# A change to a kernel

A Trainium2 kernel in raw Bass for eight cores. Each change is traced through the code before it is run; then its result is given, and at the end why.

## The inputs

From the reference program:

~~~python
kernel_name = 'mk_seq_preln_d1_jaxref_1024_e77b6c'
~~~

The reference program's inputs, by name, type and shape, before any split over the cores:

~~~text
L0_attn_x: float32 [8, 4096, 1024]
L0_attn_norm_weight: float32 [1024]
L0_attn_w_qkv: float32 [384, 1024]
L0_attn_temperature: float32 [8, 1, 1]
L0_attn_w_out: float32 [1024, 128]
L0_ffn_W_Q: float32 [1024, 1024]
L0_ffn_W_K: float32 [1024, 1024]
L0_ffn_W_O: float32 [1024, 1024]
L0_ffn_W_inv: float32 [1024, 1024]
L0_ffn_V_fwd: float32 [8, 1024, 64]
L0_ffn_W_fwd: float32 [8, 1024, 64]
L0_ffn_U_fwd: float32 [8, 1024, 64]
L0_ffn_b_fwd: float32 [8, 1024]
L0_ffn_V_inv: float32 [8, 1024, 64]
L0_ffn_W_inv_exp: float32 [8, 1024, 64]
L0_ffn_U_inv: float32 [8, 1024, 64]
L0_ffn_b_inv: float32 [8, 1024]
L0_ffn_router_w1: float32 [1024, 1024]
L0_ffn_router_b1: float32 [1024]
L0_ffn_router_w2: float32 [8, 1024]
L0_ffn_router_b2: float32 [8]
L0_ffn_alpha_bi: float32 []
L0_ffn_expert_bias: float32 [8]
~~~

## The kernel

This version passes the check below. Parts that the changes do not touch are left out, as marked.

~~~python
import numpy as np
import concourse.bass as bass
import concourse.mybir as mybir
from concourse.bass_utils import run_bass_kernel_spmd
F32 = mybir.dt.float32
BF16 = mybir.dt.bfloat16
AF = mybir.ActivationFunctionType
ALU = mybir.AluOpType
AX = mybir.AxisListType
D = 1024
T = 4096
NCH = 8
HEADS = 8
KEXP = 8
KR = 512
TILE = 512
NT = T // TILE
EPS_LN = 1e-5
EPS_RMS = 1e-6
def _pack_cm(m):
    r, c = m.shape
    return np.ascontiguousarray(
        m.reshape(r // 128, 128, c).transpose(1, 0, 2).reshape(128, -1))
def _pack_halves(m):
    p = _pack_cm(m).reshape(128, NCH, 2, 512)
    return np.ascontiguousarray(p.transpose(0, 2, 1, 3).reshape(128, -1))
def _tiles(xb):
    return np.ascontiguousarray(
        xb.reshape(NT, TILE, NCH, 128).transpose(0, 3, 2, 1).reshape(NT * 128, NCH * TILE))
def _host_prep(inp):
# ... lines 31 to 58 left out
    for name, key in (("r2b", "router_b2"), ("eb", "expert_bias")):
        col = np.zeros((128, 1), dtype=np.float32)
        col[0:16, 0] = np.tile(g["L0_ffn_" + key].reshape(8), 2)
# ... lines 62 to 87 left out
FOLD = {"UO": 0, "hF": 16, "M": 32, "vF": 48, "hI": 56, "vI": 72, "C": 80, "BF": 88, "BI": 96, "end": 104}
def _pieces():
    order = []
    for t in range(NT):
        order += [("x", t, 0), ("x", t, 1)]
    for q in (0, 2):
        order += [("U", q), ("U", q + 1), ("WOT", q), ("WOT", q + 1)]
    order += [("R1T", q) for q in range(2)]
    order += [("WQ", q) for q in range(4)]
    order += [("R1T", q) for q in range(2, 4)]
    return {p: i for i, p in enumerate(order)}
PIECE = _pieces()
def rch(ap_, c, w=TILE):
    return ap_[:, c * w:(c + 1) * w]
PROJ_AT = [(), (0,), (1, 2), (), (3,), (4, 5), (6, 7), ()]
def _vorder():
    order = []
    for s in range(NT):
        for k in range(NCH):
            if s + 1 < NT:
                order += [(s + 1, "proj", p) for p in PROJ_AT[k]]
        if s >= 1:
            order += [(s - 1, "out", k) for k in range(NCH)]
        for k in range(NCH):
            order += [(s, "yw", k), (s, "xv", k)]
    order += [(NT - 1, "out", k) for k in range(4)]
    return {g: i for i, g in enumerate(order)}
VSLOT = _vorder()
END_BANKS = (0, 1, 2, 7)
def vslot(s, what, k):
    return VSLOT[(s, what, k)]
def build_program():
    nc = bass.Bass("TRN2", target_bir_lowering=False)
    dx = nc.dram_tensor("xT", [NT * 128, NCH * TILE], F32, kind="ExternalInput").ap()
    dout = nc.dram_tensor("outT", [NT * 128, NCH * TILE], F32, kind="ExternalOutput").ap()
    dwts = nc.dram_tensor("wts_by_expert", [NT - 1, 16, TILE], BF16).ap()
# ... lines 124 to 135 left out
    ]:
        dw[name] = nc.dram_tensor(name, shape, F32, kind="ExternalInput").ap()
    def sb(name, shape, dtype):
        return nc.alloc_sbuf_tensor(name, shape, dtype).ap()
# ... lines 140 to 143 left out
    R1Tb = nc.alloc_sbuf_tensor("R1Tb", [128, NCH * D], BF16)
    Bfi = R1Tb.ap()
    R1Tb = R1Tb.ap()
    BF, BI = Bfi[:, 0:NCH * KR], Bfi[:, NCH * KR:2 * NCH * KR]
    UO = sb("UO", [128, NCH * D], BF16)
# ... lines 149 to 155 left out
    m2b = sb("m2b", [128, TILE], F32)
    varb = sb("varb", [128, TILE], F32)
    ssb0 = sb("ssb0", [128, TILE], F32)
# ... lines 159 to 162 left out
    negid = sb("negid", [128, 128], BF16)
    invd = sb("invd", [128, 128], BF16)
# ... lines 165 to 188 left out
    sumM = sb("sumM", [128, 8], F32)
# ... lines 190 to 192 left out
    SBUF_TOP = 229344
    base = (nc._sbuf_addr_for_side("left") + 31) // 32 * 32
    KB = 1024
    def at(name, shape, dtype, off):
        size = int(np.prod(shape[1:])) * mybir.dt.size(dtype)
        assert base + off + size <= SBUF_TOP, (name, base + off + size - SBUF_TOP)
        return nc.alloc_sbuf_tensor_at(name, shape, dtype, offset=base + off).ap()
    Ub = at("Ub", [128, NCH * D], BF16, 0)
    WINTb = at("WINTb", [128, NCH * D], BF16, 0)
    WINb = at("WINb", [128, NCH * D], BF16, 0)
    WOTb = at("WOTb", [128, NCH * D], BF16, 16 * KB)
    Vfb = at("Vfb", [128, NCH * KR], BF16, 16 * KB)
    Wiyb = at("Wiyb", [128, NCH * KR], BF16, 16 * KB)
    Vixb = at("Vixb", [128, NCH * KR], BF16, 24 * KB)
    Wfb = at("Wfb", [128, NCH * KR], BF16, 24 * KB)
    WQb = at("WQb", [128, NCH * D], BF16, 32 * KB)
    WKb = at("WKb", [128, NCH * D], BF16, 32 * KB)
# ... lines 210 to 218 left out
    nsqj = at("nsqj", [128, TILE], BF16, 94 * KB)
    ssb = [ssb0, at("ssb1", [128, TILE], F32, 95 * KB)]
    woutb = at("woutb", [128, D], BF16, 100 * KB)
    simsb = at("simsb", [128, 128], F32, 51 * KB)
    colsb = at("colsb", [128, 128], F32, 52 * KB)
    Ab = at("Ab", [128, 128], BF16, 53 * KB)
    ybuf = [at("ybuf0", [128, NCH * TILE], F32, 64 * KB),
            at("ybuf1", [128, NCH * TILE], F32, 0),
            at("ybuf2", [128, NCH * TILE], F32, 16 * KB)]
    cumS = at("cumS", [128, NCH * TILE], F32, 32 * KB)
    P2 = at("P2", [128, NCH * TILE], BF16, 48 * KB)
    yn = [at("yn0", [128, NCH * TILE], BF16, 88 * KB), at("yn1", [128, NCH * TILE], BF16, 56 * KB)]
    ysq0 = at("ysq0", [128, NCH * TILE], BF16, 80 * KB)
    hsb = [at(f"hsb{i}", [128, TILE], BF16, (80 + i if i < 6 else 94 + i) * KB) for i in range(8)]
    lgsb = at("lgsb", [128, TILE], F32, 46 * KB)
    accM = at("accM", [128, TILE], F32, 86 * KB)
    hiM = at("hiM", [128, TILE], BF16, 96 * KB)
    loM = at("loM", [128, TILE], BF16, 97 * KB)
    hiS = at("hiS", [128, TILE], BF16, 98 * KB)
    loS = at("loS", [128, TILE], BF16, 99 * KB)
    bank = [nc.alloc_psum_tensor(f"pb{i}", [128, 512], F32).ap() for i in range(8)]
    bank16 = [x.bitcast(BF16) for x in bank]
    names = (
        "ld_wqkv0", "ld_wqkv1", "ld_gamma", "ld_temp", "ld_mask", "ld_identf", "ld_r1b", "ld_r2b", "ld_eb",
        "ld_alpha", "ld_alpha16", "ld_nvinv", "ld_identb", "ld_wout", "ld_R2", "ld_sel", "ld_Esel", "ld_bT",
        "ld_WINT", "ld_Vf", "ld_Vix", "ld_WIN", "ld_Wiy",
        "ld_WK", "ld_Wf", "st_in0", "st_in1", "st_in2", "st_in3", "st_in4", "st_in5", "st_cast", "y_in0", "y_in1", "y_in2", "out_st",
        "consts", "wq_gv", "wq_ga", "wq_mean", "wq_c", "a_msq", "a_sq", "a_sqv", "a_m2", "a_var", "a_ln", "a_s",
        "a_qkv", "a_ev", "a_tr", "a_trs", "a_gram", "a_nsq",
        "eth", "n_sum", "n_sqrt", "n_max", "n_rec", "n_scl", "t_rk", "rk_row", "t_col", "colsb",
        "s_scale", "s_mask", "s_max", "s_exp", "s_sum", "s_rec", "s_A", "t_wat", "wat",
        "t_bO", "bO", "bias2", "fold_mm", "fold_a", "fold_v", "proj0", "res0",
        "cast", "sq", "sumM", "sumS", "hiM", "hiS", "splitM", "splitS", "negm", "msq", "negm_sb", "m2",
        "var", "ln", "rstd", "cen", "norm", "h_mm", "gelu", "lg_mm", "lg_ev", "lt", "smax", "ssub", "sexp",
        "ssum", "srec", "snv", "wprod", "wts", "wt", "wfm", "w_out", "w_in", "wmul", "e_mm", "e_ev", "v_mm", "v_ev", "carry",
    )
    S = {n: nc.alloc_semaphore(n) for n in names}
    def tensor_program(e):
        def column_sums(t_bank, lhs, src, done):
            for c in range(NCH):
                i = e.matmul(bank[t_bank], lhs, rch(src, c), start=(c == 0), stop=(c == NCH - 1))
            i.then_inc(done, 1)
        def cast(*piece):
            e.wait_ge(S["st_cast"], PIECE[piece] + 1)
        def a_stats(t, h):
            b = t % 2
            if t >= 2 and h == 0:
                e.wait_ge(S["a_var"], t - 1)
            e.wait_ge(S["a_sq"], 2 * t + h + 1)
            cast("x", t, h)
            for c in range(4 * h, 4 * h + 4):
                if c == 5:
                    e.wait_ge(S["a_sqv"], t + 1)
                e.matmul(bank[b][0:64, :], negid[:, 0:64], rch(x16[t % 3], c), start=(c == 0),
                         stop=(c == NCH - 1), tile_position=(0, 0))
                i = e.matmul(bank[b][64:128, :], invd[:, 0:64], rch(xsq, c), start=(c == 0),
                             stop=(c == NCH - 1), tile_position=(0, 64))
            i.then_inc(S["a_msq"], 1)
        def a_qkv(t, oc, h):
            g = 3 * t + oc
            cast("x", t, h)
            if g >= 4 and h == 0:
                e.wait_ge(S["a_ev"], g - 3)
            for c in range(4 * h, 4 * h + 4):
                if g == 0:
                    e.wait_ge(S["wq_c"], c + 1)
                i = e.matmul(bank[2 + g % 4], wqc[:, c * 384 + oc * 128:c * 384 + (oc + 1) * 128],
                             rch(x16[t % 3], c), start=(c == 0), stop=(c == NCH - 1))
            if h == 1:
                i.then_inc(S["a_qkv"], 1)
        def a_transpose(t):
            e.wait_ge(S["a_ev"], 3 * t + 2)
            if t >= 1:
                e.wait_ge(S["a_trs"], t)
            for k in range(4):
                e.transpose(bank16[6][:, k * 256:k * 256 + 128],
                            qk[t % 2][:, k * 128:(k + 1) * 128], identb)
                i = e.transpose(bank16[6][:, k * 256 + 128:k * 256 + 256],
                                qk[t % 2][:, TILE + k * 128:TILE + (k + 1) * 128], identb)
            i.then_inc(S["a_tr"], 1)
        def a_gram(t):
            e.wait_ge(S["a_trs"], t + 1)
            for k in range(4):
                i = e.matmul(bank[7][:, 0:128], trs[t % 2][:, k * 256:k * 256 + 128],
                             trs[t % 2][:, k * 256 + 128:k * 256 + 256],
                             start=(t == 0 and k == 0), stop=(t == NT - 1 and k == 3))
            i.then_inc(S["a_gram"], 1)
        e.wait_ge(S["consts"], 1)
        for c in range(NCH):
            e.wait_ge(S["wq_gv" if c < 6 else "wq_ga"], c % 6 + 1)
            i = e.matmul(bank[7][:, 0:384], invd, wqc[:, c * 384:(c + 1) * 384], start=(c == 0),
                         stop=(c == NCH - 1))
# ... lines 311 to 336 left out
        a_transpose(NT - 1)
        def fold_group(g, lhs, lw, lo, rhs, rw, ro):
            if g >= 4:
                e.wait_ge(S["fold_a" if g % 2 == 0 else "fold_v"], (g - 4) // 2 + 1)
            for c in range(NCH):
                i = e.matmul(bank[g % 4], lhs[:, c * lw + lo:c * lw + lo + 128],
                             rhs[:, c * rw + ro:c * rw + ro + 512] if rw < D else
                             rhs.rearrange("p (q c n) -> p q c n", q=4, c=NCH)[:, ro // 256:ro // 256 + 2, c, :],
                             start=(c == 0), stop=(c == NCH - 1))
            i.then_inc(S["fold_mm"], 1)
        def fold_wide(name, k0, k1, lhs, rhs):
            for k in range(k0, k1):
                if name == "M":
                    fold_group(FOLD[name] + k, lhs, D, (k % 8) * 128, rhs, D, (k // 8) * 512)
                elif name == "hF":
                    if k in (0, 2, 4, 6):
                        cast("WQ", k // 2)
                    fold_group(FOLD[name] + k, lhs, 256, (k % 8) // 2 * 2048 + (k % 2) * 128, rhs, 512,
                               (k // 8) * 4096)
                elif name == "UO":
                    fold_group(FOLD[name] + k, lhs, 512, (k % 8) // 4 * 4096 + (k % 4) * 128,
                               rhs, 512, (k // 8) * 4096)
                else:
                    fold_group(FOLD[name] + k, lhs, D, (k % 8) * 128, rhs, 512, (k // 8) * 4096)
        def fold_narrow(name, lhs, rhs):
            for k in range(NCH):
                if name == "vF":
                    fold_group(FOLD[name] + k, lhs, 256, k // 2 * 2048 + (k % 2) * 128, rhs, KR, 0)
                else:
                    fold_group(FOLD[name] + k, lhs, D, k * 128, rhs, KR, 0)
        e.wait_ge(S["a_var"], NT)
        cast("WOT", 1)
        fold_wide("UO", 0, 1, Ub, WOTb)
        a_gram(NT - 1)
        fold_wide("UO", 1, 4, Ub, WOTb)
        cast("U", 3)
        fold_wide("UO", 4, 6, Ub, WOTb)
        e.wait_ge(S["n_rec"], 1)
        e.wait_ge(S["ld_identf"], 16)
        e.wait_ge(S["a_ev"], 3 * NT)
        e.transpose(bank[4][0:1, 0:128], rqk[:, 1:2], identf).then_inc(S["t_rk"], 1)
        fold_wide("UO", 6, 8, Ub, WOTb)
        cast("WOT", 3)
        fold_wide("UO", 8, 10, Ub, WOTb)
        e.wait_ge(S["rk_row"], 1)
        e.matmul(bank[5][:, 0:128], ones1F, rkrow, start=True, stop=True).then_inc(S["t_col"], 1)
        fold_wide("UO", 10, 16, Ub, WOTb)
        e.wait_ge(S["ld_bT"], 16)
        e.wait_ge(S["colsb"], 1)
        for half in range(2):
            for c in range(NCH):
                for j in range(4):
                    i = e.matmul(bank[4][32 * j:32 * j + 32, half * 128:(half + 1) * 128],
                                 bTb[:, c * 32:(c + 1) * 32],
                                 WOTb[:, half * 4096 + c * 512 + j * 128:half * 4096 + c * 512 + (j + 1) * 128],
                                 start=(c == 0), stop=(c == NCH - 1), tile_position=(0, 32 * j))
        i.then_inc(S["t_bO"], 1)
        fold_wide("hF", 0, 2, WQb, R1Tb)
        e.wait_ge(S["s_A"], 1)
        e.wait_ge(S["ld_wout"], 16)
        for half in range(2):
            e.matmul(bank[6 + half], Ab, woutb[:, half * 512:(half + 1) * 512], start=True,
                     stop=True).then_inc(S["t_wat"], 1)
        fold_wide("hF", 2, 6, WQb, R1Tb)
        e.wait_ge(S["wat"], 2)
        e.wait_ge(S["bO"], 1)
        for oc in range(NCH):
            if oc >= 2:
                e.wait_ge(S["res0"], oc - 1)
            e.matmul(bank[4 + oc % 2], WATb[:, oc * 128:(oc + 1) * 128], vfm[:, 0:TILE], start=True,
                     stop=True).then_inc(S["proj0"], 1)
            if oc == 2:
                cast("R1T", 3)
            fold_wide("hF", 6 + oc, 7 + oc, WQb, R1Tb)
        fold_wide("hF", 14, 16, WQb, R1Tb)
        e.wait_ge(S["ld_WINT"], 16)
        fold_wide("M", 0, 16, WINTb, WQb)
        e.wait_ge(S["cast"], NCH)
        column_sums(6, negid, yn[0], S["negm"])
        e.wait_ge(S["sq"], NCH)
        column_sums(7, invd, ysq0, S["msq"])
        e.wait_ge(S["ld_Vf"], 16)
        fold_narrow("vF", WQb, Vfb)
        e.wait_ge(S["fold_a"], FOLD["vF"] // 2)
        e.wait_ge(S["fold_v"], FOLD["vF"] // 2)
        fold_wide("hI", 0, 16, Mb, R1Tb)
        e.wait_ge(S["ld_Vix"], 16)
        fold_narrow("vI", Mb, Vixb)
        e.wait_ge(S["ld_WIN"], 16)
        e.wait_ge(S["ld_Wiy"], 16)
        fold_narrow("C", WINb, Wiyb)
        e.wait_ge(S["ld_WK"], 16)
        e.wait_ge(S["ld_Wf"], 16)
        fold_narrow("BF", WKb, Wfb)
        e.wait_ge(S["fold_a"], FOLD["BF"] // 2)
        e.wait_ge(S["fold_v"], FOLD["BF"] // 2)
        fold_narrow("BI", WKb, Cb)
        def v_bank(g):
            if g >= 4:
                e.wait_ge(S["v_ev"], g - 3)
            return 3 + g % 4
        def h_group(s, br, jc):
            n = 16 * s + (8 if br else 0) + jc
            if n >= 2:
                e.wait_ge(S["gelu"], n - 1)
            w = AhI if br else AhF
            for c in range(NCH):
                i = e.matmul(bank[n % 2], w[:, c * D + jc * 128:c * D + (jc + 1) * 128],
                             rch(yn[s % 2], c), start=(c == 0), stop=(c == NCH - 1))
            i.then_inc(S["h_mm"], 1)
        def logits(s, b):
            e.wait_ge(S["gelu"], 16 * s + 4 * b + 4)
            if b == 0 and s >= 1:
                e.wait_ge(S["wfm"], s)
            for j in range(4):
                k = 4 * b + j
                i = e.matmul(bank[2][32 * j:32 * j + 32, :], rch(R2b, k, 32), hsb[k % 8],
                             start=(b == 0), stop=(b == 3), tile_position=(0, 32 * j))
            i.then_inc(S["lg_mm"], 1)
        def proj(s, oc):
            k = v_bank(vslot(s, "proj", oc))
            e.matmul(bank[k], WATb[:, oc * 128:(oc + 1) * 128], vfm[:, s * TILE:(s + 1) * TILE],
                     start=True, stop=True).then_inc(S["v_mm"], 1)
        def mean(s):
            e.wait_ge(S["splitM"], s)
            e.wait_ge(S["var"], s)
            e.matmul(bank[7], negid, hiM, start=True, stop=False)
            e.matmul(bank[7], negid, loM, start=False, stop=True).then_inc(S["negm"], 1)
        def squares(s):
            e.wait_ge(S["splitS"], s)
            e.wait_ge(S["negm_sb"], s)
            e.matmul(bank[7], invd, hiS, start=True, stop=False)
            e.matmul(bank[7], invd, loS, start=False, stop=True).then_inc(S["msq"], 1)
        def branch_mm(s, what, kc):
            k = v_bank(vslot(s, what, kc))
            wide = (BF, BI) if what == "yw" else (AvF, AvI)
            w = wide[kc // 4]
            for c in range(NCH):
                i = e.matmul(bank[k], w[:, c * KR + (kc % 4) * 128:c * KR + (kc % 4 + 1) * 128],
                             rch(yn[s % 2], c), start=(c == 0), stop=(c == NCH - 1))
            i.then_inc(S["v_mm"], 1)
        def end_bank(g):
            if g >= 4:
                e.wait_ge(S["e_ev"], g - 3)
            return bank[END_BANKS[g % 4]]
        def end_spread(i):
            for j in range(4):
                e.matmul(end_bank(4 * i + j), Eselb[32 * j:32 * j + 32, i * 128:(i + 1) * 128],
                         wfm[32 * j:32 * j + 32, :], start=True, stop=True,
                         tile_position=(32 * j, 0)).then_inc(S["e_mm"], 1)
        def end_out(dst, dc, k0, k1, start, stop):
            for kc in range(k0, k1):
                if dc == 0:
                    e.wait_ge(S["e_ev"], kc + 1)
                i = e.matmul(dst, UO[:, kc * D + dc * 128:kc * D + (dc + 1) * 128], rch(P2, kc),
                             start=(start and kc == k0), stop=(stop and kc == k1 - 1))
            return i
        def end_bias(dst, dc, start, stop):
            j = dc % 4
            return e.matmul(dst, bO[32 * j:32 * j + 32, (dc // 4) * 128:(dc // 4 + 1) * 128],
                            wfm[32 * j:32 * j + 32, :], start=start, stop=stop, tile_position=(32 * j, 0))
        def out_group(s, dc):
            k = v_bank(vslot(s, "out", dc))
            for kc in range(NCH):
                if dc == 0:
                    e.wait_ge(S["wmul"], NCH * s + kc + 1)
                e.matmul(bank[k], UO[:, kc * D + dc * 128:kc * D + (dc + 1) * 128], rch(P2, kc),
                         start=(kc == 0), stop=False)
        def out_bias(s, i):
            for j in range(4):
                k = 3 + vslot(s, "out", 4 * i + j) % 4
                e.matmul(bank[k], bO[32 * j:32 * j + 32, i * 128:(i + 1) * 128], wfm[32 * j:32 * j + 32, :],
                         start=False, stop=True, tile_position=(32 * j, 0)).then_inc(S["v_mm"], 1)
        def logits_by_token(s):
            e.wait_ge(S["lg_ev"], s + 1)
            for k in range(4):
                i = e.matmul(bank[2][:, k * 16:(k + 1) * 16], lgsb[:, k * 128:(k + 1) * 128], selS,
                             start=True, stop=True)
            i.then_inc(S["lt"], 1)
        def weights_by_expert(s):
            e.wait_ge(S["wts"], s + 1)
            for k in range(4):
                i = e.transpose(bank16[2][:, k * 128:(k + 1) * 128],
                                wts4[:, k * 128:(k + 1) * 128], identb)
            i.then_inc(S["wt"], 1)
# ... lines 522 to 524 left out
        for s in range(NT):
            more, last = s + 1 < NT, s + 1 == NT
            e.wait_ge(S["norm"], NCH * (s + 1))
            for jc in range(NCH):
                if s == 0 and jc < 2:
                    e.wait_ge(S["fold_a" if jc == 0 else "fold_v"], FOLD["end"] // 2 - 1)
                h_group(s, 0, jc)
                if s == 0 and jc == 1:
                    e.wait_ge(S["fold_a"], FOLD["end"] // 2)
                    e.wait_ge(S["fold_v"], FOLD["end"] // 2)
                if more:
                    for k in PROJ_AT[jc]:
# ... lines 537 to 553 left out
            for kc in range(NCH):
# ... lines 555 to 562 left out
                if last and kc == 5:
                    e.wait_ge(S["wfm"], NT)
                    e.wait_ge(S["gelu"], 16 * NT)
                    e.wait_ge(S["var"], NT)
                    end_spread(0)
        end_spread(1)
# ... lines 569 to 572 left out
        for dc in range(4):
            end_bias(bank[3 + vslot(NT - 1, "out", dc) % 4], dc, False, True).then_inc(S["v_mm"], 1)
        for dc in range(4, 8):
            end_bias(end_bank(4 + dc), dc, True, False)
        for dc in range(4, 8):
            end_out(bank[END_BANKS[dc % 4]], dc, 0, 8, False, True).then_inc(S["e_mm"], 1)
    def vector_program(e):
        for ap_, val in ((negid, -1.0 / 1024.0), (invd, 1.0 / 1024.0), (ones1F, 1.0), (onesCol, 1.0),
# ... lines 581 to 583 left out
        def a_sq_tail(t):
            part = slice(5 * TILE, NCH * TILE)
            if t == 0:
                e.wait_ge(S["st_in1"], 16)
                e.tensor_mul(xsq[:, part], stage[1][:, 512:2048], stage[1][:, 512:2048]).then_inc(S["a_sqv"], 1)
                return
            e.wait_ge(S["st_cast"], PIECE[("x", t, 1)] + 1)
            e.wait_ge(S["a_msq"], 2 * t)
            e.tensor_mul(xsq[:, part], x16[t % 3][:, part], x16[t % 3][:, part]).then_inc(S["a_sqv"], 1)
        e.wait_ge(S["ld_gamma"], 16)
        e.wait_ge(S["ld_wqkv0"], 16)
# ... lines 595 to 604 left out
        def a_var(t):
            e.wait_ge(S["a_msq"], 2 * t + 2)
            e.wait_ge(S["a_m2"], t + 1)
            if t >= 1:
                e.wait_ge(S["a_ln"], t)
            e.tensor_sub(varb[64:128, :], bank[t % 2][64:128, :], m2b[64:128, :]).then_inc(S["a_var"], 1)
        def a_qkv(t):
            e.wait_ge(S["a_s"], 2 * (t + 1))
            for oc in range(3):
                g = 3 * t + oc
                e.wait_ge(S["a_qkv"], g + 1)
                if oc < 2 and t >= 2:
                    e.wait_ge(S["a_tr"], t - 1)
                    e.wait_ge(S["a_nsq"], 2 * (t - 2) + oc + 1)
                dst = vfm[:, t * TILE:(t + 1) * TILE] if oc == 2 else rch(qk[t % 2], oc)
                e.tensor_mul(dst, bank[2 + g % 4], ssb[t % 2]).then_inc(S["a_ev"], 1)
        def a_trs(t):
            e.wait_ge(S["a_tr"], t + 1)
            if t >= 2:
                e.wait_ge(S["a_gram"], t - 1)
            e.tensor_copy(trs[t % 2], bank16[6]).then_inc(S["a_trs"], 1)
# ... lines 626 to 638 left out
            a_qkv(t)
        a_trs(NT - 1)
        def fold_ev(g):
            e.wait_ge(S["fold_mm"], g + 1)
            if g < FOLD["hF"] and g % 8 >= 4:
                e.wait_ge(S["ld_alpha"], 16)
                e.tensor_scalar_mul(fold_dst(g), bank[g % 4], alphaS).then_inc(S["fold_v"], 1)
            else:
                e.tensor_copy(fold_dst(g), bank[g % 4]).then_inc(S["fold_v"], 1)
        e.wait_ge(S["a_nsq"], 2 * NT)
        e.reduce_sum(sqn, nqk.rearrange("p (s t) -> p s t", s=2), AX.X).then_inc(S["n_sum"], 1)
        e.wait_ge(S["n_sqrt"], 1)
        e.tensor_scalar_max(rqk, rqk, 1e-12).then_inc(S["n_max"], 1)
        e.wait_ge(S["n_max"], 1)
        e.reciprocal(rqk, rqk).then_inc(S["n_rec"], 1)
        e.wait_ge(S["n_rec"], 1)
        e.wait_ge(S["eth"], 1)
        e.tensor_mul(sclq, rqk[:, 0:1], ethS).then_inc(S["n_scl"], 1)
        for g in (1, 3, 5, 7, 9):
            fold_ev(g)
        e.wait_ge(S["colsb"], 1)
        e.wait_ge(S["n_scl"], 1)
# ... lines 661 to 666 left out
        e.wait_ge(S["s_mask"], 1)
        e.reduce_max(smx1, simsb, AX.X, negate=True).then_inc(S["s_max"], 1)
        fold_ev(11)
        e.wait_ge(S["s_exp"], 1)
        e.reduce_sum(smx2, simsb, AX.X).then_inc(S["s_sum"], 1)
        e.wait_ge(S["s_sum"], 1)
        e.reciprocal(smx2, smx2).then_inc(S["s_rec"], 1)
# ... lines 674 to 677 left out
        for half in range(2):
            e.wait_ge(S["t_wat"], half + 1)
            e.tensor_copy(WATb[:, half * 512:(half + 1) * 512],
                          bank[6 + half]).then_inc(S["wat"], 1)
        e.wait_ge(S["ld_r2b"], 16)
        e.wait_ge(S["ld_eb"], 16)
        e.tensor_add(bias2, r2bS, ebS).then_inc(S["bias2"], 1)
        fold_ev(19)
        fold_ev(21)
        e.wait_ge(S["y_in0"], 16)
        for oc in range(NCH):
            e.wait_ge(S["proj0"], oc + 1)
            e.tensor_add(rch(ybuf[0], oc), rch(ybuf[0], oc), bank[4 + oc % 2]).then_inc(S["res0"], 1)
            if oc % 2 == 1:
                fold_ev(22 + oc)
        for g in range(31, 49, 2):
            fold_ev(g)
        e.wait_ge(S["msq"], 1)
        e.wait_ge(S["m2"], 1)
        e.tensor_sub(varb, bank[7], m2b).then_inc(S["var"], 1)
        def centre(s, c):
            e.tensor_add(rch(yn[s % 2], c), rch(ybuf[s % 3], c), bank[6]).then_inc(S["cen"], 1)
        def normalise(s, c):
            e.wait_ge(S["cen"], NCH * s + c + 1)
            e.tensor_mul(rch(yn[s % 2], c), rch(yn[s % 2], c), ssb0).then_inc(S["norm"], 1)
        for c in range(NCH):
            fold_ev(49 + 2 * c)
            centre(0, c)
        e.wait_ge(S["rstd"], 1)
        for c in range(NCH):
            fold_ev(65 + 2 * c)
            normalise(0, c)
        for g in range(81, FOLD["end"], 2):
            fold_ev(g)
        def residual(s, oc):
            g = vslot(s, "proj", oc)
            e.wait_ge(S["v_mm"], g + 1)
            y = rch(ybuf[s % 3], oc)
            e.tensor_add(y, y, bank[3 + g % 4]).then_inc(S["v_ev"], 1)
        def scan(s, kc):
            g = vslot(s, "yw", kc)
            n = NCH * s + kc
            e.wait_ge(S["v_mm"], g + 1)
# ... lines 721 to 723 left out
            e.tensor_tensor_scan(rch(cumS, kc), onesCol.broadcast_to([128, TILE]), bank[3 + g % 4],
                                 carry[:, kc:kc + 1] if s > 0 else 0.0, ALU.mult,
                                 ALU.add).then_inc(S["v_ev"], 1)
            e.wait_ge(S["v_ev"], g + 1)
            e.tensor_copy(carry[:, kc:kc + 1],
                          rch(cumS, kc)[:, TILE - 1:TILE]).then_inc(S["carry"], 1)
        def product(s, kc):
            g = vslot(s, "xv", kc)
            e.wait_ge(S["v_mm"], g + 1)
            e.wait_ge(S["carry"], NCH * s + kc + 1)
            e.tensor_mul(rch(cumS, kc), rch(cumS, kc), bank[3 + g % 4]).then_inc(S["v_ev"], 1)
        def weighted(s, kc):
            e.wait_ge(S["w_in"], 32 * (s + 1))
            e.wait_ge(S["v_ev"], vslot(s, "xv", kc) + 1)
            e.tensor_mul(rch(P2, kc), rch(cumS, kc), rch(P2, kc)).then_inc(S["wmul"], 1)
        def end_weighted(kc):
            e.wait_ge(S["e_mm"], kc + 1)
            e.wait_ge(S["v_ev"], vslot(NT - 1, "xv", kc) + 1)
            e.tensor_mul(rch(P2, kc), rch(cumS, kc), bank[END_BANKS[kc % 4]]).then_inc(S["e_ev"], 1)
        w8 = wts.rearrange("p (g e) -> p g e", e=8)
        def softmax_front(s):
            src = bank[2][:, 0:64].rearrange("p (g e) -> p g e", e=8)
            e.wait_ge(S["lt"], s + 1)
            e.reduce_max(smxM, src, AX.X, negate=True).then_inc(S["smax"], 1)
            e.wait_ge(S["smax"], s + 1)
            e.tensor_add(w8, src, smxM.unsqueeze(2).broadcast_to([128, 8, 8])).then_inc(S["ssub"], 1)
        def softmax_back(s):
            e.wait_ge(S["sexp"], s + 1)
            e.reduce_sum(sumM, w8, AX.X).then_inc(S["ssum"], 1)
            e.wait_ge(S["ssum"], s + 1)
            e.reciprocal(sumM, sumM).then_inc(S["srec"], 1)
            e.wait_ge(S["srec"], s + 1)
            e.tensor_mul(smxQ, nvinvS[:, s * 8:(s + 1) * 8], sumM).then_inc(S["snv"], 1)
            e.wait_ge(S["snv"], s + 1)
            e.tensor_mul(w8, w8, smxQ.unsqueeze(2).broadcast_to([128, 8, 8])).then_inc(S["wprod"], 1)
            e.wait_ge(S["wprod"], s + 1)
            e.wait_ge(S["wt"], s)
            e.tensor_copy(wts4.rearrange("p (k c e) -> p k c e", k=4, c=4)[:, :, :, 0:16],
                          wts.rearrange("p (k e) -> p k e", k=4).unsqueeze(2).broadcast_to(
                              [128, 4, 4, 16])).then_inc(S["wts"], 1)
        def add_squares(s, half):
            e.wait_ge(S["sq"], NCH * (s + 1))
            e.wait_ge(S["ln"], s)
            part = slice(half * 256, (half + 1) * 256)
            e.reduce_sum(varb[:, part], yn[s % 2].rearrange("p (c t) -> p t c", c=NCH)[:, part, :],
                         AX.X).then_inc(S["sumS"], 1)
        def split_squares(s):
            e.wait_ge(S["sumS"], 2 * s)
            e.wait_ge(S["msq"], s)
            e.tensor_copy(hiS, varb).then_inc(S["hiS"], 1)
            e.wait_ge(S["hiS"], s)
            e.tensor_sub(loS, varb, hiS).then_inc(S["splitS"], 1)
        def variance(s):
            e.wait_ge(S["msq"], s + 1)
            e.wait_ge(S["m2"], s + 1)
            e.wait_ge(S["splitS"], s)
            e.tensor_sub(varb, bank[7], m2b).then_inc(S["var"], 1)
        def output(s, dc):
            g = vslot(s, "out", dc)
            e.wait_ge(S["v_mm"], g + 1)
            y = rch(ybuf[s % 3], dc)
            e.tensor_add(y, y, bank[3 + g % 4]).then_inc(S["v_ev"], 1)
        e.wait_ge(S["ld_nvinv"], 16)
        e.wait_ge(S["bias2"], 1)
        for s in range(NT):
            more, last = s + 1 < NT, s + 1 == NT
# ... lines 790 to 827 left out
    def fold_dst(g):
        for name, dst, wide in (("BI", BI, False), ("BF", BF, False), ("C", Cb, False),
                                ("vI", AvI, False), ("hI", AhI, True), ("vF", AvF, False),
                                ("M", Mb, True), ("hF", AhF, True), ("UO", UO, True)):
            if g >= FOLD[name]:
                k = g - FOLD[name]
                return rch(dst, 2 * (k % 8) + k // 8 if wide else k)
    def scalar_program(e):
        def a_sq(t, h):
            part = slice(h * 2048, 2048 + h * 512)
            if t == 0:
                e.wait_ge(S[f"st_in{h}"], 16)
                e.activation(xsq[:, part], stage[h][:, 0:2048 - h * 1536], AF.Square).then_inc(S["a_sq"], 1)
                return
            e.wait_ge(S["st_cast"], PIECE[("x", t, h)] + 1)
            e.wait_ge(S["a_msq"], 2 * (t - 1) + h + 1)
            e.activation(xsq[:, part], x16[t % 3][:, part], AF.Square).then_inc(S["a_sq"], 1)
        def a_mean_square(t):
            e.wait_ge(S["a_msq"], 2 * t + 2)
            if t >= 1:
                e.wait_ge(S["a_s"], 2 * t)
            e.activation(m2b[64:128, :], bank[t % 2][0:64, :], AF.Square).then_inc(S["a_m2"], 1)
        def a_scale(t):
            e.wait_ge(S["a_var"], t + 1)
            e.activation(m2b[64:128, :], varb[64:128, :], AF.Ln, bias=epsA[64:128, :],
                         scale=1.0 + EPS_RMS).then_inc(S["a_ln"], 1)
            e.wait_ge(S["a_ln"], t + 1)
            if t >= 2:
                e.wait_ge(S["a_ev"], 3 * (t - 1))
            for rows in (slice(64, 128), slice(0, 64)):
                e.activation(ssb[t % 2][rows, :], m2b[64:128, :], AF.Exp, scale=-0.5).then_inc(S["a_s"], 1)
        def a_norm(t, side):
            e.wait_ge(S["a_ev"], 3 * t + side + 1)
            if t + side >= 1:
                e.wait_ge(S["a_nsq"], 2 * t + side)
            e.activation(nsqj, rch(qk[t % 2], side), AF.Square,
                         accum_out=nqk[:, side * NT + t:side * NT + t + 1]).then_inc(S["a_nsq"], 1)
# ... lines 865 to 890 left out
        a_norm(NT - 1, 1)
        def fold_ev(g):
            e.wait_ge(S["fold_mm"], g + 1)
            if g < FOLD["hF"] and g % 8 >= 4:
                e.wait_ge(S["ld_alpha"], 16)
                e.activation(fold_dst(g), bank[g % 4], AF.Copy, scale=alphaS).then_inc(S["fold_a"], 1)
            else:
                e.copy(fold_dst(g), bank[g % 4]).then_inc(S["fold_a"], 1)
        e.wait_ge(S["n_sum"], 1)
        e.activation(rqk, sqn, AF.Sqrt).then_inc(S["n_sqrt"], 1)
# ... lines 901 to 903 left out
        e.wait_ge(S["t_rk"], 1)
        e.copy(rkrow, bank[4][0:1, 0:128]).then_inc(S["rk_row"], 1)
        for g in (6, 8):
            fold_ev(g)
        e.wait_ge(S["t_col"], 1)
        e.copy(colsb, bank[5][:, 0:128]).then_inc(S["colsb"], 1)
        fold_ev(10)
        e.wait_ge(S["s_max"], 1)
        e.activation(simsb, simsb, AF.Exp, bias=smx1).then_inc(S["s_exp"], 1)
        for g in (12, 14):
            fold_ev(g)
        e.wait_ge(S["ld_alpha16"], 16)
        e.wait_ge(S["t_bO"], 1)
        e.activation(bO, bank[4][:, 0:256], AF.Copy, scale=alpha16).then_inc(S["bO"], 1)
        for g in range(16, 30, 2):
            fold_ev(g)
        for c in range(NCH):
            fold_ev(30 + 2 * c)
            e.wait_ge(S["res0"], c + 1)
            e.copy(rch(yn[0], c), rch(ybuf[0], c)).then_inc(S["cast"], 1)
            e.activation(rch(ysq0, c), rch(ybuf[0], c), AF.Square).then_inc(S["sq"], 1)
        fold_ev(46)
        def mean_square(s):
            e.wait_ge(S["negm"], s + 1)
            e.activation(m2b, bank[6 if s == 0 else 7], AF.Square).then_inc(S["m2"], 1)
        def scale(s):
            e.wait_ge(S["var"], s + 1)
            e.activation(m2b, varb, AF.Ln, bias=epsB).then_inc(S["ln"], 1)
            e.wait_ge(S["ln"], s + 1)
            e.wait_ge(S["norm"], NCH * s)
            e.activation(ssb0, m2b, AF.Exp, scale=-0.5).then_inc(S["rstd"], 1)
        mean_square(0)
        fold_ev(48)
        scale(0)
        e.activation(tabS, onesCol, AF.Gelu)
        for g in range(50, FOLD["end"], 2):
            fold_ev(g)
        def gelu(s, k):
            n = 16 * s + k
            e.wait_ge(S["h_mm"], n + 1)
            if n >= 8:
                e.wait_ge(S["lg_mm"], (n - 8) // 4 + 1)
            e.activation(hsb[n % 8], bank[n % 2], AF.Gelu,
                         bias=r1bS[:, k % 8:k % 8 + 1]).then_inc(S["gelu"], 1)
        def square(s, c):
            e.wait_ge(S["v_ev"], vslot(s, "proj", c) + 1)
            e.activation(rch(yn[s % 2], c), rch(ybuf[s % 3], c), AF.Square).then_inc(S["sq"], 1)
        e.wait_ge(S["ld_r1b"], 16)
        for s in range(NT):
            more = s + 1 < NT
            for jc in range(NCH):
                gelu(s, jc)
                if more and jc >= 1:
                    for k in PROJ_AT[jc - 1]:
                        square(s + 1, k)
            for jc in range(NCH):
                gelu(s, 8 + jc)
                if more and jc == 3:
                    mean_square(s + 1)
                    e.activation(accM, bank[7], AF.Copy).then_inc(S["negm_sb"], 1)
            if more:
                scale(s + 1)
            e.wait_ge(S["ssub"], s + 1)
            e.activation(wts, wts, AF.Exp).then_inc(S["sexp"], 1)
            e.wait_ge(S["wt"], s + 1)
            e.copy(wfm, bank16[2][:, 0:TILE]).then_inc(S["wfm"], 1)
            if more:
                e.activation(tabS, onesCol, AF.Gelu)
    def sync_program(e):
        def stage_in(src, *piece):
            n = PIECE[piece]
            if n >= 6:
                e.wait_ge(S["st_cast"], n - 5)
            if n in (6, 7):
                e.wait_ge(S["a_sq"], n - 5)
            if n == 7:
                e.wait_ge(S["a_sqv"], 1)
            e.dma_start(out=stage[n % 6], in_=src).then_inc(S[f"st_in{n % 6}"], 16)
        def x_load(t):
            for h in range(2):
                stage_in(dx[t * 128:(t + 1) * 128, h * 2048:(h + 1) * 2048], "x", t, h)
        def weight_load(name, q):
            stage_in(dw[name][:, q * 2048:(q + 1) * 2048], name, q)
# ... lines 987 to 1008 left out
        for q in range(2, 4):
            weight_load("R1T", q)
        def load(s):
            e.dma_start(out=ybuf[s % 3], in_=dx[s * 128:(s + 1) * 128, :]).then_inc(S[f"y_in{s % 3}"], 16)
        e.wait_ge(S["a_qkv"], 3 * NT)
        e.wait_ge(S["a_msq"], 2 * NT)
        load(0)
        e.wait_ge(S["fold_mm"], FOLD["BF"])
        load(1)
        e.wait_ge(S["fold_mm"], FOLD["BI"])
        load(2)
        for s in range(NT - 1):
# ... lines 1021 to 1023 left out
            if s >= 1:
                e.wait_ge(S["v_mm"], vslot(s - 1, "out", NCH - 1) + 1)
            for h in range(2):
                src = dwts[s].rearrange("(k h) t -> h k t", h=2)[h]
                e.dma_start(out=P2[64 * h:64 * h + 64, :].rearrange("p (k t) -> p k t", k=NCH),
                            in_=src.unsqueeze(0).broadcast_to([64, NCH, TILE])).then_inc(S["w_in"], 16)
            for q in range(4):
                e.wait_ge(S["v_ev"], vslot(s, "out", 2 * q + 1) + 1)
                e.dma_start(out=dout[s * 128:(s + 1) * 128, q * 1024:(q + 1) * 1024],
                            in_=ybuf[s % 3][:, q * 1024:(q + 1) * 1024]).then_inc(S["out_st"], 16)
            if s + 3 < NT:
                e.wait_ge(S["out_st"], 64 * (s + 1))
                load(s + 3)
        s = NT - 1
        for dc in range(NCH):
            if dc < 4:
                e.wait_ge(S["v_ev"], vslot(s, "out", dc) + 1)
            else:
                e.wait_ge(S["e_ev"], dc + 5)
            e.dma_start(out=dout[s * 128:(s + 1) * 128, dc * TILE:(dc + 1) * TILE],
                        in_=rch(ybuf[s % 3], dc)).then_inc(S["out_st"], 16)
        e.wait_ge(S["out_st"], 64 * (NT - 1) + 16 * NCH)
    def gpsimd_program(e):
        def load(dst, name, key):
            e.dma_start(out=dst, in_=dw[name]).then_inc(S[key], 16)
        def stage_out(dst, *piece):
            n = PIECE[piece]
            e.wait_ge(S[f"st_in{n % 6}"], 16 * (n // 6 + 1))
            e.tensor_copy(dst, stage[n % 6]).then_inc(S["st_cast"], 1)
        def x_cast(t):
            if t >= 3:
                e.wait_ge(S["a_qkv"], 3 * (t - 2))
                e.wait_ge(S["a_sq"], 2 * (t - 2))
            for h in range(2):
                stage_out(x16[t % 3][:, h * 2048:(h + 1) * 2048], "x", t, h)
        def weight_cast(dst, name, q):
            stage_out(dst[:, q * 2048:(q + 1) * 2048], name, q)
# ... lines 1061 to 1071 left out
                weight_cast(dst, name, q)
                weight_cast(dst, name, q + 1)
        for q in range(2):
            weight_cast(R1Tb, "R1T", q)
        e.wait_ge(S["wq_c"], NCH)
        for q in range(4):
            weight_cast(WQb, "WQ", q)
        for q in range(2, 4):
            weight_cast(R1Tb, "R1T", q)
        e.wait_ge(S["t_bO"], 1)
        load(WINTb, "WINT", "ld_WINT")
        load(Vfb, "Vf", "ld_Vf")
        load(Vixb, "Vix", "ld_Vix")
        e.wait_ge(S["fold_mm"], FOLD["vF"])
        load(WINb, "WIN", "ld_WIN")
        e.wait_ge(S["fold_mm"], FOLD["hI"])
        load(Wiyb, "Wiy", "ld_Wiy")
        load(WKb, "WK", "ld_WK")
        e.wait_ge(S["fold_mm"], FOLD["C"])
        load(Wfb, "Wf", "ld_Wf")
        for s in range(1, NT):
            y, out = ybuf[s % 3], yn[s % 2]
            for c in range(1, NCH):
                e.wait_ge(S["v_ev"], vslot(s, "proj", c) + 1)
                if c == 1:
                    e.wait_ge(S["cen"], NCH * s)
                    e.tensor_add(accM, rch(y, 0), rch(y, 1)).then_inc(S["sumM"], 1)
                else:
                    e.wait_ge(S["sumM"], 7 * (s - 1) + c - 1)
                    e.tensor_add(accM, accM, rch(y, c)).then_inc(S["sumM"], 1)
            e.wait_ge(S["sumM"], 7 * s)
            e.wait_ge(S["negm"], s)
            e.tensor_copy(hiM, accM).then_inc(S["hiM"], 1)
            e.wait_ge(S["hiM"], s)
            e.tensor_sub(loM, accM, hiM).then_inc(S["splitM"], 1)
            e.wait_ge(S["negm_sb"], s)
            e.wait_ge(S["splitS"], s)
            for c in range(NCH):
                e.tensor_add(rch(out, c), rch(y, c), accM).then_inc(S["cen"], 1)
            e.wait_ge(S["rstd"], s + 1)
            for c in range(NCH):
                e.wait_ge(S["cen"], NCH * s + c + 1)
                e.tensor_mul(rch(out, c), rch(out, c), ssb0).then_inc(S["norm"], 1)
    with nc.Block() as block:
        block.tensor(tensor_program)
        block.vector(vector_program)
        block.scalar(scalar_program)
        block.sync(sync_program)
        block.gpsimd(gpsimd_program)
    return nc
def kernel(**inputs):
    xs, w = _host_prep(inputs)
    nc = build_program()
# ... lines 1125 to 1136 left out
~~~

## The check

Each version is built for the chip and then run in the instruction-level simulator with its race detector on. The run must end, and the outputs must be finite and agree with the reference within bounds. A version can fail by a data race, a semaphore race, a deadlock, NaN or inf, wrong values, a read of memory that it has not written, or a refusal by the build. The simulator fills memory that was never written with NaN and refuses most reads of bytes that still belong to an earlier tile.

## Change 1, to the kernel above

~~~diff
--- before.py
+++ after.py
@@ -228,7 +228,6 @@
     cumS = at("cumS", [128, NCH * TILE], F32, 32 * KB)
     P2 = at("P2", [128, NCH * TILE], BF16, 48 * KB)
     yn = [at("yn0", [128, NCH * TILE], BF16, 88 * KB), at("yn1", [128, NCH * TILE], BF16, 56 * KB)]
-    ysq0 = at("ysq0", [128, NCH * TILE], BF16, 80 * KB)
     hsb = [at(f"hsb{i}", [128, TILE], BF16, (80 + i if i < 6 else 94 + i) * KB) for i in range(8)]
     lgsb = at("lgsb", [128, TILE], F32, 46 * KB)
     accM = at("accM", [128, TILE], F32, 86 * KB)
@@ -248,16 +247,12 @@
         "eth", "n_sum", "n_sqrt", "n_max", "n_rec", "n_scl", "t_rk", "rk_row", "t_col", "colsb",
         "s_scale", "s_mask", "s_max", "s_exp", "s_sum", "s_rec", "s_A", "t_wat", "wat",
         "t_bO", "bO", "bias2", "fold_mm", "fold_a", "fold_v", "proj0", "res0",
-        "cast", "sq", "sumM", "sumS", "hiM", "hiS", "splitM", "splitS", "negm", "msq", "negm_sb", "m2",
+        "sq", "sumM", "sumS", "hiM", "hiS", "splitM", "splitS", "negm", "msq", "negm_sb", "m2",
         "var", "ln", "rstd", "cen", "norm", "h_mm", "gelu", "lg_mm", "lg_ev", "lt", "smax", "ssub", "sexp",
         "ssum", "srec", "snv", "wprod", "wts", "wt", "wfm", "w_out", "w_in", "wmul", "e_mm", "e_ev", "v_mm", "v_ev", "carry",
     )
     S = {n: nc.alloc_semaphore(n) for n in names}
     def tensor_program(e):
-        def column_sums(t_bank, lhs, src, done):
-            for c in range(NCH):
-                i = e.matmul(bank[t_bank], lhs, rch(src, c), start=(c == 0), stop=(c == NCH - 1))
-            i.then_inc(done, 1)
         def cast(*piece):
             e.wait_ge(S["st_cast"], PIECE[piece] + 1)
         def a_stats(t, h):
@@ -364,6 +359,17 @@
                     fold_group(FOLD[name] + k, lhs, 256, k // 2 * 2048 + (k % 2) * 128, rhs, KR, 0)
                 else:
                     fold_group(FOLD[name] + k, lhs, D, k * 128, rhs, KR, 0)
+        def mean(s):
+            e.wait_ge(S["splitM"], s + 1)
+            if s >= 1:
+                e.wait_ge(S["var"], s)
+            e.matmul(bank[7], negid, hiM, start=True, stop=False)
+            e.matmul(bank[7], negid, loM, start=False, stop=True).then_inc(S["negm"], 1)
+        def squares(s):
+            e.wait_ge(S["splitS"], s + 1)
+            e.wait_ge(S["negm_sb"], s + 1)
+            e.matmul(bank[7], invd, hiS, start=True, stop=False)
+            e.matmul(bank[7], invd, loS, start=False, stop=True).then_inc(S["msq"], 1)
         e.wait_ge(S["a_var"], NT)
         cast("WOT", 1)
         fold_wide("UO", 0, 1, Ub, WOTb)
@@ -411,12 +417,10 @@
         fold_wide("hF", 14, 16, WQb, R1Tb)
         e.wait_ge(S["ld_WINT"], 16)
         fold_wide("M", 0, 16, WINTb, WQb)
-        e.wait_ge(S["cast"], NCH)
-        column_sums(6, negid, yn[0], S["negm"])
-        e.wait_ge(S["sq"], NCH)
-        column_sums(7, invd, ysq0, S["msq"])
+        mean(0)
         e.wait_ge(S["ld_Vf"], 16)
         fold_narrow("vF", WQb, Vfb)
+        squares(0)
         e.wait_ge(S["fold_a"], FOLD["vF"] // 2)
         e.wait_ge(S["fold_v"], FOLD["vF"] // 2)
         fold_wide("hI", 0, 16, Mb, R1Tb)
@@ -457,16 +461,6 @@
             k = v_bank(vslot(s, "proj", oc))
             e.matmul(bank[k], WATb[:, oc * 128:(oc + 1) * 128], vfm[:, s * TILE:(s + 1) * TILE],
                      start=True, stop=True).then_inc(S["v_mm"], 1)
-        def mean(s):
-            e.wait_ge(S["splitM"], s)
-            e.wait_ge(S["var"], s)
-            e.matmul(bank[7], negid, hiM, start=True, stop=False)
-            e.matmul(bank[7], negid, loM, start=False, stop=True).then_inc(S["negm"], 1)
-        def squares(s):
-            e.wait_ge(S["splitS"], s)
-            e.wait_ge(S["negm_sb"], s)
-            e.matmul(bank[7], invd, hiS, start=True, stop=False)
-            e.matmul(bank[7], invd, loS, start=False, stop=True).then_inc(S["msq"], 1)
         def branch_mm(s, what, kc):
             k = v_bank(vslot(s, what, kc))
             wide = (BF, BI) if what == "yw" else (AvF, AvI)
@@ -645,6 +639,25 @@
                 e.tensor_scalar_mul(fold_dst(g), bank[g % 4], alphaS).then_inc(S["fold_v"], 1)
             else:
                 e.tensor_copy(fold_dst(g), bank[g % 4]).then_inc(S["fold_v"], 1)
+        def add_squares(s, half):
+            e.wait_ge(S["sq"], NCH * (s + 1))
+            if s >= 1:
+                e.wait_ge(S["ln"], s)
+            part = slice(half * 256, (half + 1) * 256)
+            e.reduce_sum(varb[:, part], yn[s % 2].rearrange("p (c t) -> p t c", c=NCH)[:, part, :],
+                         AX.X).then_inc(S["sumS"], 1)
+        def split_squares(s):
+            e.wait_ge(S["sumS"], 2 * (s + 1))
+            if s >= 1:
+                e.wait_ge(S["msq"], s)
+            e.tensor_copy(hiS, varb).then_inc(S["hiS"], 1)
+            e.wait_ge(S["hiS"], s + 1)
+            e.tensor_sub(loS, varb, hiS).then_inc(S["splitS"], 1)
+        def variance(s):
+            e.wait_ge(S["msq"], s + 1)
+            e.wait_ge(S["m2"], s + 1)
+            e.wait_ge(S["splitS"], s + 1)
+            e.tensor_sub(varb, bank[7], m2b).then_inc(S["var"], 1)
         e.wait_ge(S["a_nsq"], 2 * NT)
         e.reduce_sum(sqn, nqk.rearrange("p (s t) -> p s t", s=2), AX.X).then_inc(S["n_sum"], 1)
         e.wait_ge(S["n_sqrt"], 1)
@@ -692,22 +705,15 @@
                 fold_ev(22 + oc)
         for g in range(31, 49, 2):
             fold_ev(g)
-        e.wait_ge(S["msq"], 1)
-        e.wait_ge(S["m2"], 1)
-        e.tensor_sub(varb, bank[7], m2b).then_inc(S["var"], 1)
-        def centre(s, c):
-            e.tensor_add(rch(yn[s % 2], c), rch(ybuf[s % 3], c), bank[6]).then_inc(S["cen"], 1)
-        def normalise(s, c):
-            e.wait_ge(S["cen"], NCH * s + c + 1)
-            e.tensor_mul(rch(yn[s % 2], c), rch(yn[s % 2], c), ssb0).then_inc(S["norm"], 1)
-        for c in range(NCH):
-            fold_ev(49 + 2 * c)
-            centre(0, c)
-        e.wait_ge(S["rstd"], 1)
-        for c in range(NCH):
-            fold_ev(65 + 2 * c)
-            normalise(0, c)
-        for g in range(81, FOLD["end"], 2):
+        add_squares(0, 0)
+        fold_ev(49)
+        fold_ev(51)
+        add_squares(0, 1)
+        split_squares(0)
+        for g in range(53, 61, 2):
+            fold_ev(g)
+        variance(0)
+        for g in range(61, FOLD["end"], 2):
             fold_ev(g)
         def residual(s, oc):
             g = vslot(s, "proj", oc)
@@ -761,23 +767,6 @@
             e.tensor_copy(wts4.rearrange("p (k c e) -> p k c e", k=4, c=4)[:, :, :, 0:16],
                           wts.rearrange("p (k e) -> p k e", k=4).unsqueeze(2).broadcast_to(
                               [128, 4, 4, 16])).then_inc(S["wts"], 1)
-        def add_squares(s, half):
-            e.wait_ge(S["sq"], NCH * (s + 1))
-            e.wait_ge(S["ln"], s)
-            part = slice(half * 256, (half + 1) * 256)
-            e.reduce_sum(varb[:, part], yn[s % 2].rearrange("p (c t) -> p t c", c=NCH)[:, part, :],
-                         AX.X).then_inc(S["sumS"], 1)
-        def split_squares(s):
-            e.wait_ge(S["sumS"], 2 * s)
-            e.wait_ge(S["msq"], s)
-            e.tensor_copy(hiS, varb).then_inc(S["hiS"], 1)
-            e.wait_ge(S["hiS"], s)
-            e.tensor_sub(loS, varb, hiS).then_inc(S["splitS"], 1)
-        def variance(s):
-            e.wait_ge(S["msq"], s + 1)
-            e.wait_ge(S["m2"], s + 1)
-            e.wait_ge(S["splitS"], s)
-            e.tensor_sub(varb, bank[7], m2b).then_inc(S["var"], 1)
         def output(s, dc):
             g = vslot(s, "out", dc)
             e.wait_ge(S["v_mm"], g + 1)
@@ -920,23 +909,25 @@
         for c in range(NCH):
             fold_ev(30 + 2 * c)
             e.wait_ge(S["res0"], c + 1)
-            e.copy(rch(yn[0], c), rch(ybuf[0], c)).then_inc(S["cast"], 1)
-            e.activation(rch(ysq0, c), rch(ybuf[0], c), AF.Square).then_inc(S["sq"], 1)
+            e.activation(rch(yn[0], c), rch(ybuf[0], c), AF.Square).then_inc(S["sq"], 1)
         fold_ev(46)
         def mean_square(s):
             e.wait_ge(S["negm"], s + 1)
-            e.activation(m2b, bank[6 if s == 0 else 7], AF.Square).then_inc(S["m2"], 1)
+            e.activation(m2b, bank[7], AF.Square).then_inc(S["m2"], 1)
+            e.activation(accM, bank[7], AF.Copy).then_inc(S["negm_sb"], 1)
         def scale(s):
             e.wait_ge(S["var"], s + 1)
             e.activation(m2b, varb, AF.Ln, bias=epsB).then_inc(S["ln"], 1)
             e.wait_ge(S["ln"], s + 1)
-            e.wait_ge(S["norm"], NCH * s)
+            if s >= 1:
+                e.wait_ge(S["norm"], NCH * s)
             e.activation(ssb0, m2b, AF.Exp, scale=-0.5).then_inc(S["rstd"], 1)
         mean_square(0)
-        fold_ev(48)
+        for g in range(48, 62, 2):
+            fold_ev(g)
         scale(0)
         e.activation(tabS, onesCol, AF.Gelu)
-        for g in range(50, FOLD["end"], 2):
+        for g in range(62, FOLD["end"], 2):
             fold_ev(g)
         def gelu(s, k):
             n = 16 * s + k
@@ -960,7 +951,6 @@
                 gelu(s, 8 + jc)
                 if more and jc == 3:
                     mean_square(s + 1)
-                    e.activation(accM, bank[7], AF.Copy).then_inc(S["negm_sb"], 1)
             if more:
                 scale(s + 1)
             e.wait_ge(S["ssub"], s + 1)
@@ -1089,23 +1079,29 @@
         load(WKb, "WK", "ld_WK")
         e.wait_ge(S["fold_mm"], FOLD["C"])
         load(Wfb, "Wf", "ld_Wf")
-        for s in range(1, NT):
+        for s in range(NT):
             y, out = ybuf[s % 3], yn[s % 2]
             for c in range(1, NCH):
-                e.wait_ge(S["v_ev"], vslot(s, "proj", c) + 1)
+                if s == 0:
+                    e.wait_ge(S["res0"], c + 1)
+                else:
+                    e.wait_ge(S["v_ev"], vslot(s, "proj", c) + 1)
                 if c == 1:
-                    e.wait_ge(S["cen"], NCH * s)
+                    if s >= 1:
+                        e.wait_ge(S["cen"], NCH * s)
                     e.tensor_add(accM, rch(y, 0), rch(y, 1)).then_inc(S["sumM"], 1)
                 else:
-                    e.wait_ge(S["sumM"], 7 * (s - 1) + c - 1)
+                    e.wait_ge(S["sumM"], 7 * s + c - 1)
                     e.tensor_add(accM, accM, rch(y, c)).then_inc(S["sumM"], 1)
-            e.wait_ge(S["sumM"], 7 * s)
-            e.wait_ge(S["negm"], s)
+            e.wait_ge(S["sumM"], 7 * (s + 1))
+            if s >= 1:
+                e.wait_ge(S["negm"], s)
             e.tensor_copy(hiM, accM).then_inc(S["hiM"], 1)
-            e.wait_ge(S["hiM"], s)
+            e.wait_ge(S["hiM"], s + 1)
             e.tensor_sub(loM, accM, hiM).then_inc(S["splitM"], 1)
-            e.wait_ge(S["negm_sb"], s)
-            e.wait_ge(S["splitS"], s)
+            e.wait_ge(S["negm"], s + 1)
+            e.wait_ge(S["negm_sb"], s + 1)
+            e.wait_ge(S["splitS"], s + 1)
             for c in range(NCH):
                 e.tensor_add(rch(out, c), rch(y, c), accM).then_inc(S["cen"], 1)
             e.wait_ge(S["rstd"], s + 1)
~~~

### Trace

1. The diff, hunk by hunk.
- `ysq0` (80 KB, 8 KB long) goes.
- The semaphore name `"cast"` goes; `"sq"` and the others stay.
- `column_sums` goes from the tensor program.
- `mean` and `squares` move up in the tensor program, and their counts rise by one (`splitM` s+1, `splitS` s+1, `negm_sb` s+1). The `var` wait is guarded for s=0. The bank is 7.
- Tensor fold stage: after `fold_wide("M", 0, 16, ...)` comes `mean(0)`; after `fold_narrow("vF", ...)` comes `squares(0)`. The two column sums into banks 6 and 7 go.
- Vector: `add_squares`, `split_squares` and `variance` move up with counts raised. `centre` and `normalise` for tile 0 go. The order is now folds to 47, `add_squares(0,0)`, 49, 51, `add_squares(0,1)`, `split_squares(0)`, 53 to 59, `variance(0)`, 61 onwards.
- Scalar: `yn[0]` now receives squares instead of a copy. `mean_square` reads bank 7 and also writes `accM`. Folds 48 to 60 go before `scale(0)`.
- GpSimd: the loop starts at s=0, waits `res0` for that tile, and makes `sumM`, `hiM`, `splitM`, `cen`, `norm` for tile 0.

2. Removed names. `cast(*piece)` in the tensor program waits `S["st_cast"]`, not `S["cast"]`; its two printed uses (the wait before `column_sums`, the copy's increment) both go. The printed uses of `ysq0` go as well. Nothing printed refers to either afterwards.

3. Counts of the moved helpers. Per tile `splitM` rises by 1, now from s=0, so tile s makes it s+1, and `mean(s)` waits `s + 1`. `sumM` rises by 7 per tile: at s=0, c=2 the wait is `7*0 + 2 - 1` = 1, after one add; at c=7 it is 6; then `7 * (s + 1)` = 7. At s=3, c=2 it is 22 = 21 + 1. At s=7 the end is 56. `sq` is 8 per tile and `sumS` 2 per tile, and the waits 8(s+1) and 2(s+1) fit. `cen` and `norm` keep 8 per tile, made now by GpSimd for tile 0 too. The arithmetic closes.

4. Scalar and Vector up to the new point. Fold numbers: UO 0-15, hF 16-31, M 32-47, vF 48-55, hI 56-71, vI 72-79, C 80-87, BF 88-95, BI 96-103. The scalar loop runs `fold_ev(30 + 2 * c)`, so 30 to 44, each with a square of `ybuf[0]` into `yn[0]` after `res0` c+1. Then comes `fold_ev(46)`. Vector evacuates 31 to 47, then `add_squares(0, 0)` waits `sq` 8, which the c=7 square gives after fold 44. These need `fold_mm` up to 48 at most, which M's last group gives. `add_squares` writes `varb`; the earlier reader is `a_scale`'s Ln, and Vector's `a_qkv` had waited `a_s` 2*(t+1) past it. No block or open access arises so far.

5. What does `mean(0)` need? Its first line is `e.wait_ge(S["splitM"], s + 1)`, so `splitM` >= 1. The only printed increment is on GpSimd: `e.tensor_sub(loM, accM, hiM).then_inc(S["splitM"], 1)`, in the s=0 trip of `for s in range(NT):`. Before the diff the tensor engine at this place waited only for the scalar engine (`cast`, `sq`), which did not pass through GpSimd.

6. Where does GpSimd stand in its own program when the tensor engine reaches `mean(0)`? Its order before the loop, in printed lines, is:
`e.wait_ge(S["t_bO"], 1)`, loads of WINT, Vf, Vix;
`e.wait_ge(S["fold_mm"], FOLD["vF"])`, that is 48, load WIN;
`e.wait_ge(S["fold_mm"], FOLD["hI"])`, that is 56, loads of Wiy and WK;
`e.wait_ge(S["fold_mm"], FOLD["C"])`, that is 80, load Wf;
only then the loop. The diff leaves these waits above the loop and does not move the s=0 work ahead of them.

7. Can `fold_mm` reach 56 without `mean(0)`? `fold_mm` rises by one per `fold_group`, all on the tensor engine. After `fold_wide("M", 0, 16, ...)` it stands at 16 + 16 + 16 = 48. The next line is `mean(0)`, and group 48 is the first of `fold_narrow("vF", WQb, Vfb)` below it. The tensor instruction stream has its own program counter, and a wait holds what follows it; the Trainium skill's TensorE page says matmuls start and complete in program order, with only weight loads pulled ahead. Groups 48 to 55 therefore do not issue while the wait on `splitM` is unmet. `fold_mm` stays at 48.

8. The cycle by value: GpSimd passes 48, issues the WIN load, and stops at `fold_mm` >= 56. The tensor engine stops at `splitM` >= 1, which stands at 0. Group 55 needs `mean(0)` to be passed; `splitM` 1 needs group 55, and then group 79 for the wait on 80. Neither value can move on any schedule.

9. Could another engine break it? Vector stops at `fold_ev(49)`, which waits `fold_mm` 50. Scalar stops at `mean_square(0)`, which waits `negm` 1, set by `mean(0)`. Sync, after `load(0)`, stops at `fold_mm` >= FOLD["BF"] = 88. None of them increments `splitM` or `fold_mm`. Lines 1061 to 1071 of the GpSimd program are left out, but they precede these waits and lie outside the tile loop, so they cannot bring the loop forward.

10. Remaining places, briefly. `accM` at 86 KB lies where `ysq0` was written in the same phase. `hiM` to `loS` at 96 to 99 KB would be written earlier than before; the map of lines 210 to 218 is left out, so what else lies there is not settled. GpSimd's operands are SBUF only (`accM`, `hiM`, `loM`, `ybuf`, `yn`, `ssb0`), which fits the skill's rule that GpSimd cannot touch PSUM; bank 7 is copied to `accM` by the scalar engine. None of the tile 0 GpSimd writes is reached before the stop.

11. Could a race be reported sooner than the stop? The new accesses that do run are the squares into `yn[0]`, at the place where a copy was written before, and `add_squares(0,0)`, held by `sq` 8. Both are ordered, as step 4 shows. No new operand illegal for its engine was found either.

12. Weighing: one fault is certain on every schedule, the wait cycle between `mean(0)` on the tensor engine and the `fold_mm` >= 56 wait on GpSimd. Nothing found comes before it. The forecast is that the run stops with all engines waiting: a deadlock.

Verdict before the run: it deadlocks (chance of passing: 2 in 100).

### Result

The version deadlocked.

~~~text
DeadlockException: Deadlock detected!
simulate(): machine quiescent with 5 timeline(s) still parked — deadlock:
  Core 0: PL waits for PE, PE waits for PL.
  Core 0: PL is stuck at I-7959 (EventSemaphore, just before kernel.py:1038): fold_mm (Sem176) is 48 and must be >= 56. PE I-1216 (Matmult, kernel.py:337) would add 1, but comes 12 instructions after I-1204, where PE is stuck; 55 more instructions would add to it.
  Core 0: PE is stuck at I-1204 (EventSemaphore, just before kernel.py:366): splitM (Sem186) is 0 and must be >= 1. PL I-7987 (TensorTensor, kernel.py:1101) would add 1, but comes 28 instructions after I-7959, where PL is stuck; 7 more instructions would add to it.
  Core 0: SP is stuck at I-7743 (EventSemaphore, just before kernel.py:1002): fold_mm (Sem176) is 48 and must be >= 88. PE I-1216 (Matmult, kernel.py:337) would add 1, but comes 12 instructions after I-1204, where PE is stuck; 55 more instructions would add to it.
  Core 0: ACT is stuck at I-7016 (EventSemaphore, just before kernel.py:916): negm (Sem188) is 0 and must be >= 1. PE I-1206 (Matmult, kernel.py:367) would add 1, but comes 2 instructions after I-1204, where PE is stuck; 7 more instructions would add to it.
  Core 0: DVE is stuck at I-5457 (EventSemaphore, just before kernel.py:641): fold_mm (Sem176) is 48 and must be >= 50. PE I-1216 (Matmult, kernel.py:337) would add 1, but comes 12 instructions after I-1204, where PE is stuck; 55 more instructions would add to it.
~~~

## Trying a fix

Steps 5 to 8 found this cycle: PL at I-7959 has fold_mm 48 of 56, and PE at I-1204 has splitM 0 of 1. Tile 0's sums and split must precede PL's vF wait; the fold_mm 32 wait keeps accM's write after group 30, as ysq0's was.

~~~diff
--- before.py
+++ after.py
@@ -1073,13 +1073,6 @@
         load(Vfb, "Vf", "ld_Vf")
         load(Vixb, "Vix", "ld_Vix")
-        e.wait_ge(S["fold_mm"], FOLD["vF"])
-        load(WINb, "WIN", "ld_WIN")
-        e.wait_ge(S["fold_mm"], FOLD["hI"])
-        load(Wiyb, "Wiy", "ld_Wiy")
-        load(WKb, "WK", "ld_WK")
-        e.wait_ge(S["fold_mm"], FOLD["C"])
-        load(Wfb, "Wf", "ld_Wf")
-        for s in range(NT):
-            y, out = ybuf[s % 3], yn[s % 2]
+        def channel_sum(s):
+            y = ybuf[s % 3]
             for c in range(1, NCH):
                 if s == 0:
@@ -1100,4 +1093,17 @@
             e.wait_ge(S["hiM"], s + 1)
             e.tensor_sub(loM, accM, hiM).then_inc(S["splitM"], 1)
+        e.wait_ge(S["fold_mm"], FOLD["M"])
+        channel_sum(0)
+        e.wait_ge(S["fold_mm"], FOLD["vF"])
+        load(WINb, "WIN", "ld_WIN")
+        e.wait_ge(S["fold_mm"], FOLD["hI"])
+        load(Wiyb, "Wiy", "ld_Wiy")
+        load(WKb, "WK", "ld_WK")
+        e.wait_ge(S["fold_mm"], FOLD["C"])
+        load(Wfb, "Wf", "ld_Wf")
+        for s in range(NT):
+            y, out = ybuf[s % 3], yn[s % 2]
+            if s >= 1:
+                channel_sum(s)
             e.wait_ge(S["negm"], s + 1)
             e.wait_ge(S["negm_sb"], s + 1)
~~~

Groups 0 to 31 need no splitM, so GpSimd passes the wait for 32, takes res0 to 8 and raises splitM before group 48. Centring stays after the Wf load; squares(0) needs only Vector's splitS and Scalar's negm_sb. Every count keeps its total. The risk is the left-out memory map: accM, hiM, loM, hiS and loS are now written during the folds and may share bytes with Cb or a phase A buffer. Chance of passing: 77 in 100.

The patched version passed the check.

The run confirms that tile 0's split ahead of the wait for 56 cures the cycle; the patched version was not run on a chip. The cause's "must precede PL's vF wait" is false: that wait, for 48, is met before `mean(0)`, so the split may follow it. The precautionary wait for 32 was not tested alone. Tile 0's centring still follows the wait for 80.

## Why change 1 failed

The rule comes from the code: a wait holds everything later on its own queue, and here each side's increment lies behind the other's wait. Before the change, GpSimd had no part in tile 0's sums or centring and the tensor engine needed no `splitM` until the folds were over. The `fold_mm` waits above the loop did hold loads that folds need, but only for folds later than the count each asks for. A chip would hang too: the Trainium skill's page on debugging hangs lists an unsatisfiable set of semaphore waits as a cause.

The trace in hindsight. The forecast was right, by the true cause. Steps 6 to 8 decided it, and they hold. Step 7 cites matmul order from the TensorE page; what holds the queue is the wait itself, which the step also states. Step 5 says too much: the old `cast` and `sq` counts did pass through GpSimd, because the scalar engine's folds 32 to 44 need M groups that wait for `ld_WINT`, a load on GpSimd's queue. That load stands ahead of every `fold_mm` wait there, so it closed no cycle. Step 10's doubt about the left-out memory map at 96 to 99 KB is not settled by the failing run, since those writes were never reached; the patched version keeps them and passed in the simulator, which says nothing of the chip.

To carry over. When a step of one engine's program is made to wait for work on another engine, list the waits that stand ahead of that work on the other queue, and check that each can be met without anything that follows the new wait or depends on it.
